# A change to a kernel

A Trainium2 kernel in raw Bass. Each change is traced through the code before it is run; then its result is given, and at the end why.

## The inputs

From the reference program:

~~~python
kernel_name = 'mk_flamingo_gated_d1_seqx_r8_5dbd93'
~~~

The reference program's inputs, by name, type and shape:

~~~text
x: float32 [8, 128, 256]
ctx_2048: float32 [8, 128, 256]
g_xattn: float32 [1]
g_ffn: float32 [1]
L0_xattn_ssm_kernel: float32 [16, 256]
L0_xattn_D: float32 [16]
L0_ffn_w_norm: float32 [256]
L0_ffn_w_router: float32 [256, 32]
L0_ffn_w_gate: float32 [32, 256, 176]
L0_ffn_w_up: float32 [32, 256, 176]
L0_ffn_w_down: float32 [32, 176, 256]
L0_ffn_sw_gate: float32 [256, 704]
L0_ffn_sw_up: float32 [256, 704]
L0_ffn_sw_down: float32 [704, 256]
L0_ffn_w_shared_gate: float32 [256, 1]
~~~

## The kernel

This version passes the check below. Parts that the changes do not touch are left out, as marked.

~~~python
import concourse.bass as bass
from concourse import mybir
from contextlib import ExitStack
F32, F32R, BF16, I32, U32 = mybir.dt.float32, mybir.dt.float32r, mybir.dt.bfloat16, mybir.dt.int32, mybir.dt.uint32
ALU, ACT, AX = mybir.AluOpType, mybir.ActivationFunctionType, mybir.AxisListType
def build(nc, x, ctx, g_xattn, g_ffn, ker, skip, w_norm, w_router, w_gate, w_up, w_down, sw_gate, sw_up,
          sw_down, w_sgate, out, filt_dram, slots_dram, yexp_dram):
    B, P, L = x.shape
    NHEAD = ker.shape[0]
    HD = P // NHEAD
    E, D, F = w_gate.shape
    FS = sw_gate.shape[1]
    TOPK, CAP = 4, 128
    EPS_LN, EPS_RMS = 1e-5, 1e-6
    GB = 2
    G = B // GB
    NB = L // P
    GC = NHEAD * GB * HD
    QH = 4
    UNITS = NB * NHEAD // QH
    HALF = F // 2
    NS = FS // F
    NR = E + 1
    RW, RX = 4, 2
    UN = 2 * RW
    FIRST = 6
    FILL = 2
    ZROWS = E * CAP // P
    SKIP_ROW = 8192.0
    with ExitStack() as es:
        sb = lambda name, shape, dt=F32: es.enter_context(nc.sbuf_tensor(name, shape, dt))
        sem = lambda name: es.enter_context(nc.semaphore(name))
        bank = [es.enter_context(nc.psum_tensor(f"bank{i}", [P, 512], F32)) for i in range(8)]
        ident = sb("ident", [P, P])
        before = sb("before", [P, P], BF16)
# ... lines 36 to 43 left out
        wnc = sb("wnc", [P, 2])
        wr = sb("wr", [P, 2, NR])
        wsg = sb("wsg", [P, 2])
        x_sb = sb("x_sb", [P, B, L])
# ... lines 48 to 54 left out
        kv = sb("kv", [P, 2, NB, NHEAD, GB * HD * HD])
        prod = sb("prod", [P, 3, 512])
        oT = sb("oT", [P, 2, NB, GC])
        stats2 = sb("stats2", [P, GB, 6])
        mv2 = sb("mv2", [P, GB, 2])
        rv_in = sb("rv_in", [P, 2, GB])
        rv_sd = sb("rv_sd", [P, 2, GB])
        rv = sb("rv", [P, 2, GB])
        z_bias, b_scale, b_bias, b_gain = (sb(n, [P, GB]) for n in ("z_bias", "b_scale", "b_bias", "b_gain"))
        z = sb("z", [P, B, D])
        xnT = sb("xnT", [P, B, 2, P])
        zeros = sb("zeros", [P, D])
        top = sb("top", [P, GB, 8])
        topi = sb("topi", [P, GB, 8], U32)
        arg = sb("arg", [P, B, NR + TOPK])
        onehot = sb("onehot", [P, GB, TOPK, E])
        chosen = sb("chosen", [P, B, E], BF16)
        pick = sb("pick", [P, GB, TOPK, E])
        posc, dropf = (sb(n, [P, GB, TOPK]) for n in ("posc", "dropf"))
        pos, kept, rowf, wtmp = (sb(n, [P, B, TOPK]) for n in ("pos", "kept", "rowf", "wtmp"))
        sumr, rsum, den, rden = (sb(n, [P, B]) for n in ("sumr", "rsum", "den", "rden"))
        row_put = sb("row_put", [P, B * TOPK], I32)
        row_get = sb("row_get", [P, B * TOPK], I32)
        w_tok = sb("w_tok", [P, B, TOPK])
        w_sh = sb("w_sh", [P, B])
        sgu = [sb(n, [P, 2, 2, FS], F32R) for n in ("sgu_hi", "sgu_lo")]
        sdn = [sb(n, [HALF, NS, 2, D], F32R) for n in ("sdn_hi", "sdn_lo")]
        xs = [sb(n, [P, 2, 2, P], F32R) for n in ("xs_hi", "xs_lo")]
        aS = [sb(n, [HALF, 2, 2, P], F32R) for n in ("aS_hi", "aS_lo")]
        wgu = sb("wgu", [P, 2 * RW, 2, 2, F])
        wdn = sb("wdn", [HALF, 2 * RW, 2, D])
        act_g = sb("act_g", [P, 2, F])
        act_u = sb("act_u", [P, 2, F])
        ex = arg
        with ExitStack() as first_use:
            early = lambda name, shape: first_use.enter_context(nc.sbuf_tensor(name, shape, F32))
# ... lines 91 to 102 left out
        aT = toep_flat[0:HALF, 4 * RX * D + 4 * P:4 * RX * D + 8 * P].rearrange("p (u c t) -> p u c t", u=2, c=2)
        back = kv[:].rearrange("p g m h n -> p (g m h n)")[:, 0:B * TOPK * D].rearrange("p (t k d) -> p t k d", t=B, k=TOPK)
        def sems(names):
            return [sem(n) for n in names.split()]
        in_filt, in_gates, in_small, in_shared, filt_out, slots_zeroed, rows_put, out_done = sems(
            "in_filt in_gates in_small in_shared filt_out slots_zeroed rows_put out_done")
        in_ctx = [sem(f"in_ctx{g}") for g in range(G)]
        in_x = [sem(f"in_x{g}") for g in range(G)]
        in_toep = [sem(f"in_toep{i}") for i in range(NHEAD // QH)]
        in_w = [sem(f"in_w{i}") for i in range(RW)]
        in_xe = [sem(f"in_xe{i}") for i in range(RX)]
        y_out = [sem(f"y_out{i}") for i in range(RX)]
        in_back = [sem(f"in_back{i}") for i in range(2)]
        pool_step, consts, filt_ready, tanh_ready, gate_ready, wr_ready, split_hi, split_lo = sems(
            "pool_step consts filt_ready tanh_ready gate_ready wr_ready split_hi split_lo")
        dve_step, ve_ready, sd_ready, rq_ready, rev_ready, q_ready, t_in, t_out = sems(
            "dve_step ve_ready sd_ready rq_ready rev_ready q_ready t_in t_out")
        kv_ready, kv0_ready, unit_done, unit_read, oT_ready, oT_out = sems("kv_ready kv0_ready unit_done unit_read oT_ready oT_out")
        rv_ask, rv_got, norm_ready, gain_ready, z_ready, base_ready, xnT_out, xnT_ready, logits_done, arg_ready, ex_ready = sems(
            "rv_ask rv_got norm_ready gain_ready z_ready base_ready xnT_out xnT_ready logits_done arg_ready ex_ready")
        chosen_ready, rank_done, route_ready = sems("chosen_ready rank_done route_ready")
        xt_done, x_hi, x_lo, w_hi, w_lo, gu_done, silu_done, a_ready, at_done, at_ready, dn_done, y_ready = sems(
            "xt_done x_hi x_lo w_hi w_lo gu_done silu_done a_ready at_done at_ready dn_done y_ready")
        xs_hi_ready, xs_ready, sgu_done, ssilu_done, sa_ready, sat_done, sat_hi, sat_ready, sdn_done, sy_read = sems(
            "xs_hi_ready xs_ready sgu_done ssilu_done sa_ready sat_done sat_hi sat_ready sdn_done sy_read")
        added, tile_ready = sems("added tile_ready")
        B_OUT = bank[2]
        B_XT = bank[7]
        B_LOG = B_RANK = bank[3]
        UB = [bank[0], bank[1], bank[4], bank[5], bank[6]]
        MORE = UNITS * G // 2
        unit_bank = lambda v: UB[v % 4] if v < MORE else UB[(v - MORE) % 5]
        last_user = lambda v: v - 4 if v < MORE + 4 else v - 5
        prep_bank = lambda g, n: bank[2 + 4 * (g % 2) + n]
        def after(eng, semaphore, count, least):
            if not isinstance(count, int) or count >= least:
                eng.wait_ge(semaphore, count)
        block = es.enter_context(nc.Block())
        def w_load(eng, pair, slot):
            two = lambda w: w.rearrange("(n e) r f -> n e r f", e=2)[bass.ds(pair, 1)].rearrange(
                "n e (p c) f -> p (n e) (c f)", c=2)
            eng.dma_start(wgu[:, 2 * slot:2 * slot + 2, 0].rearrange("p e c f -> p e (c f)"), two(w_gate)).then_inc(in_w[slot], 16)
            eng.dma_start(wgu[:, 2 * slot:2 * slot + 2, 1].rearrange("p e c f -> p e (c f)"), two(w_up)).then_inc(in_w[slot], 16)
            eng.dma_start(wdn[:, 2 * slot:2 * slot + 2].rearrange("p e c f -> p e (c f)"), two(w_down)).then_inc(in_w[slot], 16)
        pair_rows = lambda t, pair: t.rearrange("(n e c) d -> n c e d", e=2, c=CAP)[bass.ds(pair, 1)].rearrange(
            "n c e d -> c (n e) d")
        @block.sync
        def _(sp):
# ... lines 151 to 175 left out
            sp.dma_start(slots_dram.rearrange("(p r) d -> p r d", r=ZROWS),
                         zeros[:].unsqueeze(1).broadcast_to((P, ZROWS, D))).then_inc(slots_zeroed, 16)
            sp.wait_ge(split_lo, 2)
            for pair in range(RW):
                w_load(sp, pair, pair)
            sp.wait_ge(rows_put, 16 * B * TOPK)
            def load_rows(pair, slot):
                sp.dma_start(xe[:, 2 * slot:2 * slot + 2], pair_rows(slots_dram, pair)).then_inc(in_xe[slot], 16)
            for pair in range(RX):
                load_rows(pair, pair)
            def pair_step(t, u, load_x=True, load_w=True, store=True):
                if load_x:
                    sp.wait_ge(xt_done, t * 2 + 2)
                    load_rows(t + 2, u % RX)
                if load_w:
                    sp.wait_ge(dn_done, t * 2)
                    w_load(sp, t + RW - 1, (u + RW - 1) % RW)
                if store:
                    n = (u + 1) % RX
                    sp.wait_ge(y_ready, t * 2)
                    sp.dma_start(pair_rows(yexp_dram, t - 1), ye[:, 2 * n:2 * n + 2]).then_inc(y_out[n], 16)
            NP = E // 2
# ... lines 198 to 203 left out
            def store_tile(t):
                sp.dma_start(out[bass.ds(t, 1)].rearrange("o p n -> p (o n)"),
                             x_sb[:, bass.ds(t, 1)].rearrange("p o n -> p (o n)")).then_inc(out_done, 16)
# ... lines 207 to 212 left out
        def products(eng, g, hh, done):
            for m in range(NB):
                half = cT[:, g % 2, m, hh * GC // 2:(hh + 1) * GC // 2].rearrange("p (n i) -> p n i", i=HD)
                n = GC // 2 // HD
                eng.tensor_tensor(
                    kv[:, g % 2, m, hh * NHEAD // 2:(hh + 1) * NHEAD // 2].rearrange("p h (b j i) -> p (h b) j i", b=GB, j=HD),
                    half.unsqueeze(3).broadcast_to((P, n, HD, HD)),
                    half.unsqueeze(2).broadcast_to((P, n, HD, HD)), ALU.mult).then_inc(done, 1)
        @block.gpsimd
        def _(pool):
# ... lines 223 to 233 left out
            def group_products(g, halves):
                pool.wait_ge(t_out, 4 * g + 2)
                if g >= 2:
                    pool.wait_ge(unit_done, UNITS * (g - 1))
                for hh in halves:
                    products(nc.gpsimd, g, hh, kv_ready)
            def scatter(p):
                pool.wait_ge(route_ready, p + 1)
                for b in range(GB * p, GB * (p + 1)):
                    for k in range(TOPK):
                        c = b * TOPK + k
                        nc.gpsimd.indirect_dma_start(
                            slots_dram, bass.IndirectOffsetOnAxis(ap=row_put[:, c:c + 1], axis=0), z[:, b, :], None,
                            bounds_check=E * CAP - 1, oob_is_err=False).then_inc(rows_put, 16)
            group_products(0, (1,))
            group_products(1, (0, 1))
            group_products(2, (0, 1))
            pool.wait_ge(split_hi, 1)
            nc.gpsimd.tensor_tensor(sgu[1][:].rearrange("p n c f -> p (n c f)"), sgu_raw.rearrange("p n c f -> p (n c f)"),
                                    sgu[0][:].rearrange("p n c f -> p (n c f)").bitcast(F32), ALU.subtract).then_inc(split_lo, 1)
            group_products(3, (0, 1))
            pool.wait_ge(split_hi, 2)
            nc.gpsimd.tensor_tensor(sdn[1][:].rearrange("p s c d -> p (s c d)"), sdn_raw.rearrange("p s c d -> p (s c d)"),
                                    sdn[0][:].rearrange("p s c d -> p (s c d)").bitcast(F32), ALU.subtract).then_inc(split_lo, 1)
            pool.wait_ge(slots_zeroed, 16)
            for p in range(G):
                scatter(p)
            with pool.Fori(0, E // UN) as i:
                for u in range(UN):
                    pool.wait_ge(w_hi, i * UN + (u + 1))
                    nc.gpsimd.tensor_tensor(gu_parts[1][:, u % 2].rearrange("p n c f -> p (n c f)"),
                                            wgu[:, u].rearrange("p n c f -> p (n c f)"),
                                            gu_parts[0][:, u % 2].rearrange("p n c f -> p (n c f)").bitcast(F32), ALU.subtract).then_inc(w_lo, 1)
            for n in range(RX):
                pool.wait_ge(y_out[n], 16 * (E // 2 // RX))
            for t in range(B):
                if t >= 2:
                    pool.wait_ge(in_back[t % 2], 16 * TOPK * (t // 2))
                for k in range(TOPK):
                    c = t * TOPK + k
                    nc.gpsimd.indirect_dma_start(back[:, t, k], None, yexp_dram, bass.IndirectOffsetOnAxis(
                        ap=row_get[:, c:c + 1], axis=0)).then_inc(in_back[t % 2], 16)
        @block.scalar
        def _(act):
            A = nc.scalar.activation
            act.dma_start(skip_sb[:], skip.rearrange("(h o) -> h o", o=1)).then_inc(in_filt, 16)
            def reverse(g):
                act.wait_ge(in_ctx[g], 16)
                if g >= 2:
                    act.wait_ge(t_in, 2 * (g - 2) + 1)
                A(ctx_rev[:, g % 2].rearrange("p b m t -> p (b m) t"),
                  ctx_sb[:, GB * g:GB * (g + 1)].rearrange("p b (m t) -> p (b m) t", m=NB)[:, :, ::-1], ACT.Copy).then_inc(rev_ready, 1)
            def root(n, gs):
                act.wait_ge(ve_ready, n)
                A(sd[:, gs], ve[:, gs], ACT.Sqrt).then_inc(sd_ready, 1)
            def normalise(g):
                act.wait_ge(rq_ready, 2 if g else 1)
                if g >= 2:
                    act.wait_ge(t_in, 2 * (g - 1))
                for j in range(GB):
                    b = GB * g + j
                    A(q_sb[:, g % 2, j], x_sb[:, b], ACT.Identity, bias=nbq[:, b:b + 1], scale=rq[:, b:b + 1]).then_inc(q_ready, 1)
            def transposed_out(g, n):
                act.wait_ge(t_in, 2 * g + n + 1)
                if g >= 2 and n == 0:
                    act.wait_ge(kv_ready, 4 * (g - 1) - 2)
                    act.wait_ge(kv0_ready, NB)
                dst = qT[:, g] if n else cT[:, g % 2]
                hb = QH * HD if n else HD
                for m in range(NB):
                    A(dst[:, m].rearrange("p (h b i) -> p b h i", b=GB, i=hb),
                      prep_bank(g, n)[:, m * GB * P:(m + 1) * GB * P].rearrange("p (b h i) -> p b h i", b=GB, i=hb),
                      ACT.Copy).then_inc(t_out, 1)
            act.wait_ge(dve_step, 1)
            A(primed[:], filt_pad[:, 0:1], ACT.Sqrt)
# ... lines 309 to 328 left out
            act.wait_ge(in_shared, 48)
            A(sgu[0][:].rearrange("p n c f -> p (n c f)"), sgu_raw.rearrange("p n c f -> p (n c f)"), ACT.Copy).then_inc(split_hi, 1)
            A(sdn[0][:].rearrange("p s c d -> p (s c d)"), sdn_raw.rearrange("p s c d -> p (s c d)"), ACT.Copy).then_inc(split_hi, 1)
            act.wait_ge(in_small, 16 * 3)
            A(wr[:, :, E], wsg[:], ACT.Copy).then_inc(wr_ready, 1)
            def roots(p):
                act.wait_ge(rv_ask, 2 * (p + 1))
                A(rv_sd[:], rv_in[:], ACT.Sqrt).then_inc(rv_got, 1)
            def rows(p):
                act.wait_ge(norm_ready, p + 1)
                for j in range(GB):
                    A(z[:, GB * p + j], B_OUT[:, j * L:(j + 1) * L], ACT.Identity, bias=z_bias[:, j:j + 1],
                      scale=rv[:, 1, j:j + 1]).then_inc(z_ready, 1)
            def base(p):
                act.wait_ge(gain_ready, 2 * (p + 1))
                for j in range(GB):
                    A(x_sb[:, GB * p + j], B_OUT[:, j * L:(j + 1) * L], ACT.Identity, bias=b_bias[:, j:j + 1],
                      scale=b_scale[:, j:j + 1]).then_inc(base_ready, 1)
            def rows_T_out(p):
                act.wait_ge(xnT_out, p + 1)
                for c in range(2):
                    A(xnT[:, GB * p:GB * (p + 1), c], B_XT[:].rearrange("p (b c t) -> p b c t", b=GB, c=2)[:, :, c], ACT.Copy,
                      scale=wnc[:, c:c + 1]).then_inc(xnT_ready, 1)
            def exps():
                act.wait_ge(arg_ready, G)
                A(ex[:], arg[:], ACT.Exp).then_inc(ex_ready, 1)
            def stage(t, u):
                after(act, sgu_done, NS * (t - 1), NS)
                A(xs[0][:, u].rearrange("p c t -> p (c t)"), xnT[:, bass.ds(t, 1)].rearrange("p o c t -> p (o c t)"),
                  ACT.Copy).then_inc(xs_hi_ready, 1)
            def sh_silu(v, u):
                act.wait_ge(sgu_done, v + 1)
                after(act, sa_ready, v - 1, 1)
                A(act_g[:, u], bank[u][:, 0:F], ACT.Silu).then_inc(ssilu_done, 1)
            def sh_aT(v, u):
                act.wait_ge(sat_done, v + 1)
                after(act, sdn_done, v - 1, 1)
                A(aS[0][:, u].rearrange("p c t -> p (c t)"), bank[4 + u][0:HALF, 0:2 * P], ACT.Copy).then_inc(sat_hi, 1)
            def ex_w(e, pair, n):
                slot = n // 2
                if n % 2 == 0:
                    act.wait_ge(in_w[slot], (pair - slot) * (48 // RW) + 48)
                after(act, gu_done, e - 1, 1)
                A(gu_parts[0][:, n % 2].rearrange("p n c f -> p (n c f)"), wgu[:, n].rearrange("p n c f -> p (n c f)"),
                  ACT.Copy).then_inc(w_hi, 1)
            for p in range(G - 1):
                if p == G - 2:
                    stage(0, 0)
                    stage(1, 1)
                roots(p)
                rows(p)
                if p < G - 2:
                    base(p)
                rows_T_out(p)
                if p == G - 2:
                    base(p)
            roots(G - 1)
            rows(G - 1)
            rows_T_out(G - 1)
            sh_silu(0, 0)
            base(G - 1)
            for v in range(1, FILL * NS):
                sh_silu(v, v % 2)
                sh_aT(v - 1, 1 - v % 2)
                if v == NS + 1:
                    stage(FILL, FILL % 2)
                if v in (NS, NS + 2):
                    ex_w((v - NS) // 2, 0, (v - NS) // 2)
            stage(FILL + 1, (FILL + 1) % 2)
            sh_aT(FILL * NS - 1, 1)
            exps()
            def ex_xT(e, u):
                act.wait_ge(xt_done, e + 1)
                after(act, gu_done, e - 1, 1)
                for c in range(2):
                    A(xT_parts[0][:, u, c], bank[2 + u][:, c * P:(c + 1) * P], ACT.Copy, scale=wnc[:, c:c + 1]).then_inc(x_hi, 1)
            def ex_silu(e, u):
                act.wait_ge(gu_done, e + 1)
                if isinstance(e, int) and e < 2:
                    act.wait_ge(sa_ready, FILL * NS)
                else:
                    act.wait_ge(a_ready, e - 1)
                A(act_g[:, u], bank[u][:, 0:F], ACT.Silu).then_inc(silu_done, 1)
            def ex_y(e, pair, n):
                act.wait_ge(dn_done, e + 1)
                slot = n // 2
                after(act, y_out[slot], (pair - slot) * (16 // RX), 1)
                A(ye[:, n], bank[6 + n % 2][:, 0:D], ACT.Copy).then_inc(y_ready, 1)
            def ex_step(t, pair, c, xt=True, gu=True, w=True, y=True):
                if xt:
                    ex_xT(t + 1, (c + 1) % 2)
                if gu:
                    ex_silu(t, c % 2)
                if w:
                    ex_w(t + 2, pair + 1, (c + 2) % UN)
                if y:
                    ex_y(t - 2, pair - 1, (c - 2) % (2 * RX))
# ... lines 426 to 440 left out
            def sh_tile(t, par, more):
                for s in range(NS):
                    sh_silu(t * NS + s, s % 2)
                    sh_aT(t * NS + (s - 1), (s + 1) % 2)
                    if s == 0 and more:
                        stage(t + 1, 1 - par)
# ... lines 447 to 452 left out
        def _(dve):
            V = nc.vector
            steps = [0]
            def step(ins):
                steps[0] += 1
                ins.then_inc(dve_step, 1)
            def settle():
                dve.wait_ge(dve_step, steps[0])
            step(V.memset(filt_pad[:, 0:P], 0.0))
            settle()
            dve.wait_ge(in_filt, 32)
            V.tensor_tensor(filt_pad[:, P:P + 1], filt_pad[:, P:P + 1], skip_sb[:], ALU.add).then_inc(filt_ready, 1)
            def q_stats(g):
                dve.wait_ge(in_x[g], 16)
                for b in range(GB * g, GB * (g + 1)):
                    step(V.bn_stats(stats[:, b], x_sb[:, b]))
            def q_ask(first, last):
                gs = slice(GB * first, GB * (last + 1))
                settle()
                for b in range(gs.start, gs.stop):
                    step(V.bn_aggr(mv[:, b], stats[:, b]))
                settle()
                V.tensor_scalar(ve[:, gs], mv[:, gs, 1], EPS_LN, None, ALU.add).then_inc(ve_ready, 1)
            def q_scales(n, first, last):
                gs = slice(GB * first, GB * (last + 1))
                dve.wait_ge(sd_ready, n)
                step(V.reciprocal(rq[:, gs], sd[:, gs]))
                settle()
                V.scalar_tensor_tensor(out=nbq[:, gs], in0=mv[:, gs, 0], scalar=-1.0, in1=rq[:, gs], op0=ALU.mult,
                                       op1=ALU.mult).then_inc(rq_ready, 1)
            def unit_mul(g, n):
                hq, lb = n // NB, n % NB
# ... lines 485 to 492 left out
                V.tensor_tensor(prod[:, v % 3].rearrange("p (n j i) -> p n j i", j=HD, i=HD),
                                unit_bank(v)[:].rearrange("p (n j i) -> p n j i", j=HD, i=HD),
                                q.unsqueeze(2).broadcast_to((P, ncols, HD, HD)), ALU.mult).then_inc(unit_read, 1)
            def unit_sum(g, n):
                hq, lb = n // NB, n % NB
                v = UNITS * g + n
                dve.wait_ge(unit_read, v + 1)
                V.tensor_reduce(oT[:, g % 2, lb].rearrange("p (b n) -> p b n", b=GB)[:, :, hq * QH * HD:(hq + 1) * QH * HD],
                                prod[:, v % 3].rearrange("p (b n i) -> p b n i", b=GB, i=HD), AX.X, ALU.add).then_inc(oT_ready, 1)
            def out_stats(p):
                dve.wait_ge(oT_out, p + 1)
                for j in range(GB):
                    step(V.bn_stats(stats2[:, j], B_OUT[:, j * L:(j + 1) * L]))
                settle()
                for j in range(GB):
                    step(V.bn_aggr(mv2[:, j], stats2[:, j]))
                settle()
                V.tensor_scalar(rv_in[:, 0], mv2[:, :, 1], EPS_LN, None, ALU.add).then_inc(rv_ask, 1)
                V.tensor_scalar(rv_in[:, 1], mv2[:, :, 1], 1.0 + EPS_RMS, EPS_LN * EPS_RMS, ALU.mult, ALU.add).then_inc(rv_ask, 1)
            def norms(p):
                dve.wait_ge(rv_got, p + 1)
                if p:
                    dve.wait_ge(base_ready, GB * p)
                step(V.reciprocal(rv[:], rv_sd[:]))
                settle()
                V.scalar_tensor_tensor(out=z_bias[:], in0=mv2[:, :, 0], scalar=-1.0, in1=rv[:, 1], op0=ALU.mult,
                                       op1=ALU.mult).then_inc(norm_ready, 1)
                if p == 0:
                    dve.wait_ge(tanh_ready, 1)
                step(V.tensor_scalar(b_gain[:], rv[:, 0], tanh_g[:, 1:2], None, ALU.mult))
                settle()
                V.tensor_scalar(b_scale[:], b_gain[:], 1.0, None, ALU.add).then_inc(gain_ready, 1)
                V.scalar_tensor_tensor(out=b_bias[:], in0=mv2[:, :, 0], scalar=-1.0, in1=b_gain[:], op0=ALU.mult,
                                       op1=ALU.mult).then_inc(gain_ready, 1)
            def choose(p):
                dve.wait_ge(logits_done, p + 1)
                ps = slice(GB * p, GB * (p + 1))
                log = B_LOG[:, 0:GB * 64].rearrange("p (b n) -> p b n", b=GB)
                for j in range(GB):
                    step(V.max(top[:, j], log[:, j, 0:E]))
                settle()
                for j in range(GB):
                    step(V.max_index(topi[:, j], top[:, j], log[:, j, 0:E]))
                step(V.tensor_tensor(arg[:, ps, 0:E], log[:, :, 0:E], top[:, :, 0:1].broadcast_to((P, GB, E)), ALU.subtract))
                step(V.tensor_scalar(arg[:, ps, E:NR], log[:, :, E:NR], -1.0, None, ALU.mult))
                V.tensor_tensor(arg[:, ps, NR:], top[:, :, 0:TOPK], top[:, :, 0:1].broadcast_to((P, GB, TOPK)),
                                ALU.subtract).then_inc(arg_ready, 1)
                settle()
                step(V.tensor_tensor(onehot[:], expert_no[:].unsqueeze(1).unsqueeze(1).broadcast_to((P, GB, TOPK, E)),
                                     topi[:, :, 0:TOPK].unsqueeze(3).broadcast_to((P, GB, TOPK, E)), ALU.is_equal))
                settle()
                with nc.allow_low_precision(reason="counts of at most one"):
                    V.tensor_reduce(chosen[:, ps], onehot[:].rearrange("p b k e -> p b e k"), AX.X, ALU.add).then_inc(chosen_ready, 1)
            def place(p):
                dve.wait_ge(rank_done, p + 1)
                ps = slice(GB * p, GB * (p + 1))
                rank = B_RANK[:, 0:GB * 64].rearrange("p (b n) -> p b n", b=GB)
                step(V.tensor_tensor(pick[:], onehot[:], rank[:, :, 0:E].unsqueeze(2).broadcast_to((P, GB, TOPK, E)), ALU.mult))
                settle()
                step(V.tensor_reduce(pos[:, ps], pick[:], AX.X, ALU.add))
                settle()
                step(V.tensor_scalar(posc[:], pos[:, ps], float(CAP - 1), None, ALU.min))
                step(V.tensor_scalar(dropf[:], pos[:, ps], float(CAP), SKIP_ROW, ALU.is_ge, ALU.mult))
                settle()
                step(V.scalar_tensor_tensor(out=rowf[:, ps], in0=topi[:, :, 0:TOPK], scalar=float(CAP), in1=posc[:],
                                            op0=ALU.mult, op1=ALU.add))
                settle()
                V.tensor_tensor(row_put[:, GB * TOPK * p:GB * TOPK * (p + 1)].rearrange("p (b k) -> p b k", b=GB), rowf[:, ps],
                                dropf[:], ALU.add).then_inc(route_ready, 1)
            def weights():
                step(V.tensor_copy(row_get[:].rearrange("p (b k) -> p b k", b=B), rowf[:]))
                step(V.tensor_scalar(kept[:], pos[:], float(CAP), None, ALU.is_lt))
                dve.wait_ge(ex_ready, 1)
                step(V.tensor_reduce(sumr[:], ex[:, :, 0:E], AX.X, ALU.add))
                step(V.tensor_scalar(den[:], ex[:, :, E], 1.0, None, ALU.add))
                settle()
                step(V.scalar_tensor_tensor(out=wtmp[:], in0=ex[:, :, NR:], scalar=tanh_g[:, 1:2], in1=kept[:], op0=ALU.mult, op1=ALU.mult))
                step(V.reciprocal(rsum[:], sumr[:]))
                step(V.reciprocal(rden[:], den[:]))
                settle()
                step(V.tensor_scalar(w_sh[:], rden[:], tanh_g[:, 1:2], None, ALU.mult))
                step(V.tensor_tensor(w_tok[:], wtmp[:], rsum[:].unsqueeze(2).broadcast_to((P, B, TOPK)), ALU.mult))
                settle()
            def stage_lo(t, u):
                dve.wait_ge(xs_hi_ready, t + 1)
                V.tensor_tensor(xs[1][:, u].rearrange("p c t -> p (c t)"), xnT[:, bass.ds(t, 1)].rearrange("p o c t -> p (o c t)"),
                                xs[0][:, u].rearrange("p c t -> p (c t)").bitcast(F32), ALU.subtract).then_inc(xs_ready, 1)
            def sh_mul(v, u):
                dve.wait_ge(ssilu_done, v + 1)
                after(dve, sat_done, v - 1, 1)
                V.tensor_tensor(act_u[:, u], act_g[:, u], bank[u][:, F:2 * F], ALU.mult).then_inc(sa_ready, 1)
            def sh_aT(v, u):
                dve.wait_ge(sat_hi, v + 1)
                V.tensor_tensor(aS[1][:, u].rearrange("p c t -> p (c t)"), bank[4 + u][0:HALF, 0:2 * P],
                                aS[0][:, u].rearrange("p c t -> p (c t)").bitcast(F32), ALU.subtract).then_inc(sat_ready, 1)
            def sh_y(t, u):
                dve.wait_ge(sdn_done, t * NS + NS)
                row = x_sb[:, bass.ds(t, 1)].rearrange("p o n -> p (o n)")
                V.scalar_tensor_tensor(out=row, in0=bank[6 + u][:, 0:D], scalar=w_sh[:, bass.ds(t, 1)], in1=row,
                                       op0=ALU.mult, op1=ALU.add).then_inc(sy_read, 1)
            def ex_xT(e, u):
                dve.wait_ge(x_hi, e * 2 + 2)
                for c in range(2):
                    V.scalar_tensor_tensor(out=xT_parts[1][:, u, c], in0=bank[2 + u][:, c * P:(c + 1) * P], scalar=wnc[:, c:c + 1],
                                           in1=xT_parts[0][:, u, c].bitcast(F32), op0=ALU.mult, op1=ALU.subtract).then_inc(x_lo, 1)
            q_stats(0)
            q_ask(0, 0)
# ... lines 600 to 604 left out
            for g in range(G):
                for n in range(UNITS):
# ... lines 607 to 614 left out
                    if g == 0 and n == 6:
                        dve.wait_ge(tanh_ready, 1)
                        V.tensor_scalar(gate_ident[:], ident[:], tanh_g[:, 0:1], None, ALU.mult).then_inc(gate_ready, 1)
                    if g >= 2 and n == 1:
                        place(g - 2)
# ... lines 620 to 626 left out
                        stage_lo(0, 0)
                        stage_lo(1, 1)
            unit_sum(G - 1, UNITS - 1)
            place(G - 2)
            out_stats(G - 1)
            norms(G - 1)
            choose(G - 1)
            sh_mul(0, 0)
            place(G - 1)
            for v in range(1, FILL * NS):
                sh_mul(v, v % 2)
                sh_aT(v - 1, 1 - v % 2)
                if v == NS + 1:
                    stage_lo(FILL, FILL % 2)
            stage_lo(FILL + 1, (FILL + 1) % 2)
            sh_aT(FILL * NS - 1, 1)
            ex_xT(0, 0)
            ex_xT(1, 1)
            weights()
            dve.wait_ge(base_ready, GB * G)
            for t in range(FILL):
                sh_y(t, t % 2)
            def ex_mul(e, u):
                dve.wait_ge(silu_done, e + 1)
                after(dve, at_done, e - 1, 1)
                V.tensor_tensor(act_u[:, u], act_g[:, u], bank[u][:, F:2 * F], ALU.mult).then_inc(a_ready, 1)
            def ex_aT(e, u):
                dve.wait_ge(at_done, e + 1)
                after(dve, dn_done, e - 1, 1)
                V.tensor_copy(aT[:, u].rearrange("p c t -> p (c t)"), bank[4 + u][0:HALF, 0:2 * P]).then_inc(at_ready, 1)
# ... lines 657 to 670 left out
            ex_aT(E - 1, 1)
            def add_row(t, u, k, count=None):
                if k == 0:
                    dve.wait_ge(in_back[u], (t - u) * (16 * TOPK // 2) + 16 * TOPK)
                    if not isinstance(t, int) or t < B - 1:
                        dve.wait_ge(sy_read, t + 1)
                else:
                    dve.wait_ge(added, t * (TOPK - 1) + k if count is None else count)
                row = x_sb[:, bass.ds(t, 1)].rearrange("p o n -> p (o n)")
                last = k == TOPK - 1 and not (isinstance(t, int) and t == B - 1)
                V.scalar_tensor_tensor(out=row, in0=back[:, bass.ds(t, 1), k].rearrange("p o n -> p (o n)"),
                                       scalar=w_tok[:, bass.ds(t, 1), k:k + 1].rearrange("p o k -> p (o k)"),
                                       in1=row, op0=ALU.mult, op1=ALU.add).then_inc(tile_ready if last else added, 1)
            def sh_tile(t, par, more, adds):
                for s in range(NS):
                    sh_mul(t * NS + s, s % 2)
                    sh_aT(t * NS + (s - 1), (s + 1) % 2)
                    if s == 0 and more:
                        stage_lo(t + 1, 1 - par)
                    if s == 1:
                        sh_y(t - 1, 1 - par)
                    adds(s)
            LOOPED = B - FILL - 2
            count_added = [LOOPED * (TOPK - 1)]
            row_done = {}
            def add_late(t, k):
                add_row(t, t % 2, k, row_done.get(t))
                if k < TOPK - 1 or t == B - 1:
                    count_added[0] += 1
                row_done[t] = count_added[0]
            LATE = [[(LOOPED, 0), (LOOPED + 1, 0)]] + [
                [(LOOPED, k), (LOOPED + 1, k), (LOOPED + 2, k - 1)] for k in range(1, TOPK)]
            sh_mul(FILL * NS, 0)
            for s in range(1, NS):
# ... lines 705 to 720 left out
        def _(pe):
            T = nc.tensor
            pe.wait_ge(consts, 4)
            def prepare_T(g, n):
                pe.wait_ge(q_ready, GB * (g + 1)) if n else pe.wait_ge(rev_ready, g + 1)
                if g >= 2:
                    pe.wait_ge(t_out, 4 * (g - 2) + 2 * (n + 1))
                for m in range(NB):
                    for j in range(GB):
                        src = q_sb[:, g % 2, j, m * P:(m + 1) * P] if n else ctx_rev[:, g % 2, j, m]
                        last = T.transpose(prep_bank(g, n)[:, (m * GB + j) * P:(m * GB + j + 1) * P], src, ident[:])
                last.then_inc(t_in, 1)
# ... lines 733 to 738 left out
                    pe.wait_ge(in_toep[hq], 16)
                else:
                    pe.wait_ge(kv_ready, NB * (2 * g + second))
                if last_user(v) >= 0 and v != MORE + 4:
                    pe.wait_ge(unit_read, last_user(v) + 1)
                for h in range(QH):
                    head = hq * QH + h
                    for m in range(lb + 1):
                        o = unit_bank(v)[:].rearrange("p (b h n) -> p b h n", b=GB, h=QH)[:, :, h]
                        last = T.matmul(o, toep[:, head, (lb - m) * P:(lb - m + 1) * P],
                                        kv[:, g % 2, m, head].rearrange("p (b n) -> p b n", b=GB), start=(m == 0), stop=(m == lb))
                last.then_inc(unit_done, 1)
            def out_T(p):
                if p == 0:
                    pe.wait_ge(t_out, 4 * G)
                    pe.wait_ge(gate_ready, 1)
                else:
                    pe.wait_ge(base_ready, GB * p)
                T.matmul(B_OUT[:], ident[:], x_sb[:, GB * p:GB * (p + 1)].rearrange("p b l -> p (b l)"), start=True, stop=False)
                pe.wait_ge(oT_ready, UNITS * (p + 1))
                for j in range(GB):
                    for lb in range(NB):
                        last = T.matmul(B_OUT[:, (j * NB + lb) * P:(j * NB + lb + 1) * P],
                                        oT[:, p % 2, lb, j * P:(j + 1) * P], gate_ident[:], start=False,
                                        stop=(j == GB - 1 and lb == NB - 1))
                last.then_inc(oT_out, 1)
            def rows_T(p):
                pe.wait_ge(z_ready, GB * (p + 1))
                for j in range(GB):
                    for c in range(2):
                        last = T.transpose(B_XT[:, (j * 2 + c) * P:(j * 2 + c + 1) * P],
                                           z[:, GB * p + j].rearrange("p (d c) -> p c d", c=2)[:, c], ident[:])
                last.then_inc(xnT_out, 1)
            def logits(p):
                pe.wait_ge(xnT_ready, 2 * (p + 1))
                pe.wait_ge(wr_ready, 1)
                if p:
                    pe.wait_ge(route_ready, p)
                for j in range(GB):
                    for c in range(2):
                        last = T.matmul(B_LOG[:, j * 64:j * 64 + NR], xnT[:, GB * p + j, c], wr[:, c], start=(c == 0), stop=(c == 1))
                last.then_inc(logits_done, 1)
            def ranks(p):
                pe.wait_ge(chosen_ready, p + 1)
                for j in range(GB):
                    b = GB * p + j
                    o = B_RANK[:, j * 64:j * 64 + E]
                    for s in range(b):
                        T.matmul(o, ones[:], chosen[:, s], start=(s == 0), stop=False)
                    last = T.matmul(o, before[:], chosen[:, b], start=(b == 0), stop=True)
                last.then_inc(rank_done, 1)
            PARTS = ((0, 0), (0, 1), (1, 0))
            def sh_gu(v, u, par, s):
                after(pe, sa_ready, v - 1, 1)
                for c in range(2):
                    for n, (a, w) in enumerate(PARTS):
                        last = T.matmul(bank[u][:, 0:2 * F].rearrange("p (n f) -> p n f", n=2), xs[a][:, par, c],
                                        sgu[w][:, :, c, s * F:(s + 1) * F], start=(c == 0 and n == 0), stop=(c == 1 and n == 2))
                last.then_inc(sgu_done, 1)
            def sh_at(v, u):
                pe.wait_ge(sa_ready, v + 1)
                after(pe, sat_ready, v - 1, 1)
                for c in range(2):
                    last = T.transpose(bank[4 + u][0:HALF, c * P:(c + 1) * P],
                                       act_u[:, u].rearrange("p (f c) -> p c f", c=2)[:, c], ident[:])
                last.then_inc(sat_done, 1)
            def sh_dn(t, v, u, par, s):
                pe.wait_ge(sat_ready, v + 1)
                if s == 0:
                    after(pe, sy_read, t - 1, 1)
                for c in range(2):
                    for n, (a, w) in enumerate(PARTS):
                        last = T.matmul(bank[6 + par][:, 0:D], aS[a][:, u, c], sdn[w][:, s, c], start=(s == 0 and c == 0 and n == 0),
                                        stop=(s == NS - 1 and c == 1 and n == 2))
                last.then_inc(sdn_done, 1)
            def sh_unit(t, par, s, first, between=()):
# ... lines 815 to 817 left out
                sh_gu(v, s % 2, par, s)
                for step in between:
                    step(G - 1)
                if s >= 1 or not first:
                    sh_at(v - 1, (s - 1) % 2)
# ... lines 823 to 826 left out
            def sh_end(t, par):
                v = (t + 1) * NS
                sh_dn(t, v - 2, 0, par, NS - 2)
                sh_at(v - 1, 1)
                sh_dn(t, v - 1, 1, par, NS - 1)
# ... lines 832 to 834 left out
            for g in range(G):
                for n in range(UNITS):
# ... lines 837 to 840 left out
                    if g == 0 and n == 6:
                        prepare_T(2, 1)
                        prepare_T(3, 0)
                    if g == 1 and n == 0:
                        prepare_T(3, 1)
                    if g >= 2 and n == 1:
                        rows_T(g - 2)
                    if g >= 2 and n == 2:
                        logits(g - 2)
                    if g >= 2 and n == 3:
                        ranks(g - 2)
                    if g and n == 3:
                        out_T(g - 1)
            rows_T(G - 2)
            logits(G - 2)
            ranks(G - 2)
            out_T(G - 1)
            pe.wait_ge(split_lo, 2)
            pe.wait_ge(unit_read, UNITS * G)
            sh_unit(0, 0, 0, True)
            sh_unit(0, 0, 1, True, between=(rows_T, logits, ranks))
            for v in range(2, FILL * NS):
                sh_unit(v // NS, v // NS % 2, v % NS, v < NS)
            sh_end(FILL - 1, (FILL - 1) % 2)
            def ex_xt(e, pair, n):
                slot = n // 2
                if n % 2 == 0:
                    pe.wait_ge(in_xe[slot], (pair - slot) * (16 // RX) + 16)
                after(pe, x_lo, e * 2 - 2, 1)
                for c in range(2):
                    last = T.transpose(bank[2 + n % 2][:, c * P:(c + 1) * P], xe[:, n].rearrange("p (d c) -> p c d", c=2)[:, c], ident[:])
                last.then_inc(xt_done, 1)
# ... lines 873 to 885 left out
            def ex_at(e, n):
                u = n % 2
                pe.wait_ge(a_ready, e + 1)
                if isinstance(e, int) and e < 2:
                    pe.wait_ge(sat_ready, FILL * NS)
                else:
                    pe.wait_ge(at_ready, e - 1)
                for c in range(2):
                    last = T.transpose(bank[4 + u][0:HALF, c * P:(c + 1) * P],
                                       act_u[:, u].rearrange("p (f c) -> p c f", c=2)[:, c], ident[:])
                last.then_inc(at_done, 1)
            def ex_dn(e, n):
                u = n % 2
                pe.wait_ge(at_ready, e + 1)
                if isinstance(e, int) and e < 2:
                    pe.wait_ge(sy_read, FILL)
                else:
                    pe.wait_ge(y_ready, e - 1)
                for c in range(2):
                    last = T.matmul(bank[6 + u][:, 0:D], aT[:, u, c], wdn[:, n, c], start=(c == 0), stop=(c == 1))
                last.then_inc(dn_done, 1)
            def ex_step(t, pair, c):
                if not isinstance(t, int) or t + 1 < E:
                    ex_xt(t + 1, pair + (c % 2), (c + 1) % (2 * RX))
                if not isinstance(t, int) or t < E:
                    ex_gu(t, c)
                if not isinstance(t, int) or t >= 2:
                    ex_dn(t - 2, (c - 2) % UN)
                if not isinstance(t, int) or 1 <= t <= E:
                    ex_at(t - 1, (c - 1) % UN)
# ... lines 916 to 937 left out
_INS = ["x", "ctx_2048", "g_xattn", "g_ffn", "L0_xattn_ssm_kernel", "L0_xattn_D", "L0_ffn_w_norm", "L0_ffn_w_router",
        "L0_ffn_w_gate", "L0_ffn_w_up", "L0_ffn_w_down", "L0_ffn_sw_gate", "L0_ffn_sw_up", "L0_ffn_sw_down",
        "L0_ffn_w_shared_gate"]
def kernel(**inputs):
# ... lines 942 to 948 left out
    for name in _INS:
        a = np.ascontiguousarray(inputs[name])
        arrays[f"in_{name}"] = a
        args.append(nc.dram_tensor(f"in_{name}", a.shape, f32, kind="ExternalInput").ap())
# ... lines 953 to 955 left out
    out = nc.dram_tensor("out", x.shape, f32, kind="ExternalOutput").ap()
    filt = nc.dram_tensor("filt_scratch", (heads, 128 + taps), f32).ap()
    slots = nc.dram_tensor("slots_scratch", (experts * 128, width), f32).ap()
    yexp = nc.dram_tensor("yexp_scratch", (experts * 128, width), f32).ap()
# ... lines 960 to 963 left out
~~~

## The check

Each version is built for the chip and then run in the instruction-level simulator with its race detector on. The run must end, and the outputs must be finite and agree with the reference within bounds. A version can fail by a data race, a semaphore race, a deadlock, NaN or inf, wrong values, a read of memory that it has not written, or a refusal by the build. The simulator fills memory that was never written with NaN and refuses most reads of bytes that still belong to an earlier tile. The race detector takes semaphore waits and drains, with what follows from them, as order. Queue order serves between TensorE's matmuls and transposes, except in the row-tile case below; on another engine it does not order a compute instruction's write after an earlier compute instruction's read, whatever the distance. It also counts as data races, when nothing orders them, two engines on one PSUM bank and 32-partition quadrant, reads included; two matmuls from different row tiles of one tiling mode into one bank and quadrant; and two Pool instructions in which different Q7 cores both read or both write the same 16 partitions, the cores being counted from each operand's start partition. A wait on an engine's compute instruction covers its earlier compute instructions. Most reads of SBUF or PSUM bytes last written under another tensor's name are refused, padding included.

## Change 1, to the kernel above

~~~diff
--- before.py
+++ after.py
@@ -64,14 +64,14 @@
         z = sb("z", [P, B, D])
         xnT = sb("xnT", [P, B, 2, P])
         zeros = sb("zeros", [P, D])
-        top = sb("top", [P, GB, 8])
-        topi = sb("topi", [P, GB, 8], U32)
+        top = sb("top", [P, B, 8])
+        topi = sb("topi", [P, B, 8], U32)
         arg = sb("arg", [P, B, NR + TOPK])
         onehot = sb("onehot", [P, GB, TOPK, E])
         chosen = sb("chosen", [P, B, E], BF16)
         pick = sb("pick", [P, GB, TOPK, E])
-        posc, dropf = (sb(n, [P, GB, TOPK]) for n in ("posc", "dropf"))
-        pos, kept, rowf, wtmp = (sb(n, [P, B, TOPK]) for n in ("pos", "kept", "rowf", "wtmp"))
+        rowf, dropf = (sb(n, [P, GB, TOPK]) for n in ("rowf", "dropf"))
+        pos, posc, kept, wtmp = (sb(n, [P, B, TOPK]) for n in ("pos", "posc", "kept", "wtmp"))
         sumr, rsum, den, rden = (sb(n, [P, B]) for n in ("sumr", "rsum", "den", "rden"))
         row_put = sb("row_put", [P, B * TOPK], I32)
         row_get = sb("row_get", [P, B * TOPK], I32)
@@ -350,7 +350,7 @@
                     A(xnT[:, GB * p:GB * (p + 1), c], B_XT[:].rearrange("p (b c t) -> p b c t", b=GB, c=2)[:, :, c], ACT.Copy,
                       scale=wnc[:, c:c + 1]).then_inc(xnT_ready, 1)
             def exps():
-                act.wait_ge(arg_ready, G)
+                act.wait_ge(arg_ready, 3)
                 A(ex[:], arg[:], ACT.Exp).then_inc(ex_ready, 1)
             def stage(t, u):
                 after(act, sgu_done, NS * (t - 1), NS)
@@ -529,17 +529,14 @@
                 ps = slice(GB * p, GB * (p + 1))
                 log = B_LOG[:, 0:GB * 64].rearrange("p (b n) -> p b n", b=GB)
                 for j in range(GB):
-                    step(V.max(top[:, j], log[:, j, 0:E]))
-                settle()
-                for j in range(GB):
-                    step(V.max_index(topi[:, j], top[:, j], log[:, j, 0:E]))
-                step(V.tensor_tensor(arg[:, ps, 0:E], log[:, :, 0:E], top[:, :, 0:1].broadcast_to((P, GB, E)), ALU.subtract))
-                step(V.tensor_scalar(arg[:, ps, E:NR], log[:, :, E:NR], -1.0, None, ALU.mult))
-                V.tensor_tensor(arg[:, ps, NR:], top[:, :, 0:TOPK], top[:, :, 0:1].broadcast_to((P, GB, TOPK)),
-                                ALU.subtract).then_inc(arg_ready, 1)
+                    step(V.max(top[:, GB * p + j], log[:, j, 0:E]))
+                step(V.tensor_copy(arg[:, ps, 0:NR], log[:, :, 0:NR]))
+                settle()
+                for j in range(GB):
+                    step(V.max_index(topi[:, GB * p + j], top[:, GB * p + j], log[:, j, 0:E]))
                 settle()
                 step(V.tensor_tensor(onehot[:], expert_no[:].unsqueeze(1).unsqueeze(1).broadcast_to((P, GB, TOPK, E)),
-                                     topi[:, :, 0:TOPK].unsqueeze(3).broadcast_to((P, GB, TOPK, E)), ALU.is_equal))
+                                     topi[:, ps, 0:TOPK].unsqueeze(3).broadcast_to((P, GB, TOPK, E)), ALU.is_equal))
                 settle()
                 with nc.allow_low_precision(reason="counts of at most one"):
                     V.tensor_reduce(chosen[:, ps], onehot[:].rearrange("p b k e -> p b e k"), AX.X, ALU.add).then_inc(chosen_ready, 1)
@@ -551,17 +548,23 @@
                 settle()
                 step(V.tensor_reduce(pos[:, ps], pick[:], AX.X, ALU.add))
                 settle()
-                step(V.tensor_scalar(posc[:], pos[:, ps], float(CAP - 1), None, ALU.min))
+                step(V.scalar_tensor_tensor(out=rowf[:], in0=topi[:, ps, 0:TOPK], scalar=float(CAP), in1=pos[:, ps],
+                                            op0=ALU.mult, op1=ALU.add))
                 step(V.tensor_scalar(dropf[:], pos[:, ps], float(CAP), SKIP_ROW, ALU.is_ge, ALU.mult))
                 settle()
-                step(V.scalar_tensor_tensor(out=rowf[:, ps], in0=topi[:, :, 0:TOPK], scalar=float(CAP), in1=posc[:],
-                                            op0=ALU.mult, op1=ALU.add))
-                settle()
-                V.tensor_tensor(row_put[:, GB * TOPK * p:GB * TOPK * (p + 1)].rearrange("p (b k) -> p b k", b=GB), rowf[:, ps],
+                V.tensor_tensor(row_put[:, GB * TOPK * p:GB * TOPK * (p + 1)].rearrange("p (b k) -> p b k", b=GB), rowf[:],
                                 dropf[:], ALU.add).then_inc(route_ready, 1)
+            def arguments():
+                V.tensor_tensor(arg[:, :, 0:E], arg[:, :, 0:E], top[:, :, 0:1].broadcast_to((P, B, E)), ALU.subtract).then_inc(arg_ready, 1)
+                V.tensor_scalar(arg[:, :, E:NR], arg[:, :, E:NR], -1.0, None, ALU.mult).then_inc(arg_ready, 1)
+                V.tensor_tensor(arg[:, :, NR:], top[:, :, 0:TOPK], top[:, :, 0:1].broadcast_to((P, B, TOPK)),
+                                ALU.subtract).then_inc(arg_ready, 1)
             def weights():
-                step(V.tensor_copy(row_get[:].rearrange("p (b k) -> p b k", b=B), rowf[:]))
+                step(V.tensor_scalar(posc[:], pos[:], float(CAP - 1), None, ALU.min))
                 step(V.tensor_scalar(kept[:], pos[:], float(CAP), None, ALU.is_lt))
+                settle()
+                step(V.scalar_tensor_tensor(out=row_get[:].rearrange("p (b k) -> p b k", b=B), in0=topi[:, :, 0:TOPK],
+                                            scalar=float(CAP), in1=posc[:], op0=ALU.mult, op1=ALU.add))
                 dve.wait_ge(ex_ready, 1)
                 step(V.tensor_reduce(sumr[:], ex[:, :, 0:E], AX.X, ALU.add))
                 step(V.tensor_scalar(den[:], ex[:, :, E], 1.0, None, ALU.add))
@@ -636,6 +639,8 @@
             for v in range(1, FILL * NS):
                 sh_mul(v, v % 2)
                 sh_aT(v - 1, 1 - v % 2)
+                if v == 2:
+                    arguments()
                 if v == NS + 1:
                     stage_lo(FILL, FILL % 2)
             stage_lo(FILL + 1, (FILL + 1) % 2)
@@ -748,13 +753,15 @@
                         last = T.matmul(o, toep[:, head, (lb - m) * P:(lb - m + 1) * P],
                                         kv[:, g % 2, m, head].rearrange("p (b n) -> p b n", b=GB), start=(m == 0), stop=(m == lb))
                 last.then_inc(unit_done, 1)
-            def out_T(p):
+            def out_x(p):
                 if p == 0:
                     pe.wait_ge(t_out, 4 * G)
-                    pe.wait_ge(gate_ready, 1)
                 else:
                     pe.wait_ge(base_ready, GB * p)
                 T.matmul(B_OUT[:], ident[:], x_sb[:, GB * p:GB * (p + 1)].rearrange("p b l -> p (b l)"), start=True, stop=False)
+            def out_T(p):
+                if p == 0:
+                    pe.wait_ge(gate_ready, 1)
                 pe.wait_ge(oT_ready, UNITS * (p + 1))
                 for j in range(GB):
                     for lb in range(NB):
@@ -850,9 +857,11 @@
                     if g >= 2 and n == 3:
                         ranks(g - 2)
                     if g and n == 3:
+                        out_x(g - 1)
                         out_T(g - 1)
             rows_T(G - 2)
             logits(G - 2)
+            out_x(G - 1)
             ranks(G - 2)
             out_T(G - 1)
             pe.wait_ge(split_lo, 2)
~~~

### Trace

1. The diff, hunk by hunk.
 - Buffers: `top`/`topi` go from [P,GB,8] to [P,B,8]. `rowf` shrinks to GB and `posc` grows to B.
 - `exps` waits `arg_ready` 3 instead of G.
 - `choose`: per-batch `top`/`topi` slots; raw logits copied from `B_LOG` (bank 3) into `arg[:, ps, 0:NR]`; the three argument operations leave.
 - `place`: `rowf` from `topi` and unclamped `pos`; clamp removed; one settle fewer.
 - New `arguments()`: three in-place or fresh writes of `arg`, each incrementing `arg_ready`.
 - `weights`: clamp, settle, `row_get` (I32) computed directly.
 - DVE calls `arguments()` at v == 2.
 - PE: `out_T` splits into `out_x` (bank 2, start=True) and `out_T`; the `gate_ready` wait moves after the x matmul; `out_x(G-1)` precedes `ranks(G-2)`.

2. Sizes. `group_products(3, ...)` and the G loops fit G = 4, so B = 8. `top` and `topi` each grow by 6*8*4 = 192 bytes. `posc` grows by 96 and `rowf` shrinks by 96. Net growth is 384 bytes per partition. The whole total cannot be formed because many allocations are left out, so a small residual risk stays.

3. `choose` ordering. Does `max_index` read a settled `top`? The two `V.max` and the `tensor_copy` are steps, and `settle()` follows before `max_index`. `topi` is settled before `onehot`. The `tensor_copy` is PSUM to SBUF in fp32, which VectorE may do. Its write is `arg[:, 2p:2p+2, 0:NR]`, disjoint for p = 0..3.

4. Does PE overwrite bank 3 while DVE still reads logits? `ranks(p)` waits `chosen_ready` p+1, incremented by the reduce issued after two settles that cover the copy, `V.max` and `max_index`. Closed by `pe.wait_ge(chosen_ready, p + 1)`. The next `logits(p+1)` waits `route_ready` p+1, after `place(p)` settled its `pick` read of the ranks.

5. `rowf` is now shared across p. `place(p)` reads it in the `row_put` instruction, which increments `route_ready` and not `dve_step`; does `place(p+1)` overwrite it unordered? For p+1 = 1: `place(1)` begins with `dve.wait_ge(rank_done, 2)`. That increment comes from `ranks(1)`, issued on PE after `logits(1)`, which executed `pe.wait_ge(route_ready, 1)`. So `row_put` of p = 0 is complete. For p+1 = 3: `rank_done` 4 comes from `ranks(3)` in `between=(rows_T, logits, ranks)`, after `logits(3)` waited `route_ready` 3. The write-after-read is closed through PE, for `dropf` and `rowf` alike. The middle trip, p+1 = 2, goes the same way through `route_ready` 2.

6. Inside `place`, `rowf` and `dropf` both read `pos` after its settle, and do not read each other. The following settle covers both before `row_put`. The removed settle guarded only `posc` before `rowf`, a dependence that no longer exists.

7. Values of `row_put`. For pos < 128, `posc` equalled `pos`, so the row is unchanged. For pos >= 128, the sum is topi*128 + pos + 8192. The log stride of 64 columns holds NR = E+1, so E <= 63 and E*CAP <= 8064. Every dropped row exceeds `bounds_check=E * CAP - 1`, and `oob_is_err=False` skips it. The numbers are far below 2^24, exact in fp32.

8. `arguments()`. It runs after `choose(G-1)`, whose settles finish all `top` and `arg` columns 0:NR. The three outputs are columns 0:E, E:NR and NR:, mutually disjoint; the first two have identical input and output patterns. Their waits on earlier writes are already satisfied by the `settle()` calls of `choose`, so missing step increments do no harm. Both SBUF inputs start at partition 0. Columns NR: are written for all B before `Exp`, so no unwritten byte reaches it.

9. `arg_ready`: does count 3 mean all? Exactly three increments exist in the printed code, all from `arguments()`, in DVE order. `act.wait_ge(arg_ready, 3)` therefore covers all three writes, and the old per-p increment is gone. `exps` writes `ex`, the same buffer, after them. Later DVE reads follow `ex_ready` 1.

10. Could v == 2 fail to occur, or cycle with ACT? `ex_w` is placed at v = NS and NS+2 inside range(1, 2*NS), and the loop's expert 1 load needs NS+2 < 2*NS, so NS >= 3 and v = 2 exists. `arguments()` itself waits on nothing. ACT reaches `exps()` only after its fill loop, which DVE feeds without needing `ex_ready`. No cycle.

11. `weights`. `posc` and `kept` are steps from settled `pos`; the new settle precedes the `row_get` instruction. `topi` of all 8 batches has been written under its own name and is never overwritten now. The result is topi*128 + min(pos,127), the old value. Output I32 from fp32 arithmetic is as legal here as in `row_put`. The final settle covers `row_get`. Is Pool's gather ordered? Pool waits `y_out`, whose last stores follow `y_ready`, `dn_done`, `at_ready` and thus DVE work issued after that final settle. Closed.

12. `out_x(G-1)` before `ranks(G-2)`: a deadlock? It waits `base_ready` GB*3 = 6, i.e. `base(2)` on ACT. That follows `rows_T_out(2)`, which needs `xnT_out` 3 from `rows_T(2)`, issued earlier on PE. It also needs `gain_ready` 6 from `norms(2)`. `rows_T(2)` already needs `rows(2)`, hence `norm_ready` 3 from the same `norms(2)`, whose two gain instructions then wait only on DVE itself (`tanh_ready` is for p = 0). Nothing there waits for `rank_done`. Lines 620 to 626 are left out, but this chain does not depend on them: `norms(2)` is already under way before `logits(2)` can run. DVE's `place(2)` waits for ranks afterwards. No cycle.

13. Bank 2 under the early `out_x(3)`: are readers finished? `base_ready` 6 comes after `rows(2)` and `base(2)` on ACT, and `rows(2)` followed `rv_got`, which followed the settled `out_stats(2)` reads. The open accumulation group is in bank 2 and `ranks(2)` writes bank 3; the Trainium skill's PSUM page says `first_mm` clears bits only in its own bank, so the group's partial sum survives. `x_sb` batches 6 and 7 are changed only by `base(3)`, after `oT_out` 4.

14. `out_x(0)` ahead of `gate_ready`: it reads `ident` and `x_sb`, and `t_out` 16 releases bank 2 from the preparations. `gate_ident` is read only in `out_T`, after `pe.wait_ge(gate_ready, 1)`. Left-out bodies of `unit`, `unit_mul`, `sh_unit`, `ex_gu` and `kernel` are not judged.

15. Weighing. No fault was found. The riskiest new access is the reuse of the GB-wide `rowf` in `place(p+1)` over the unstepped read of `place(p)`; `pe.wait_ge(route_ready, p)` in `logits`, followed by `rank_done`, closes it. What remains is 384 bytes of space and unseen lines. The forecast is a pass.

Verdict before the run: it passes the check (chance of passing: 92 in 100).

### Result

The version passed the check.

## Why change 1 passed

A near version failed with a data race:

~~~text
PsumBankConflict: PSUM bank conflict (core 0): Activation READ(bank3) and the earlier DVE READ(bank3) both use PSUM bank 3, partitions 0-31, and nothing orders them: the earlier instruction is DVE instruction #71 and engine Activation is only synchronized with DVE instructions through #66.
Prior Instruction I-1236 : DVE Max out=[dt.float32@top_set+8:[[64, 128], [1, 8]]] in=[dt.float32@bank3_set+64:[[512, 128], [1, 32]]]  update:S[dve_step]++1
Current Instruction I-609 : ACT Activation wait:S[logits_done]>=1 out=[dt.float32@arg_set:[[296, 128], [37, 2], [1, 33]]] in=[dt.float32@bank3_set:[[512, 128], [64, 2], [1, 33]], 0, 1, 0] func=ActivationFunctionType.Copy  update:S[logit_kept]++1
~~~

From that version to this one (the hunks that bear on the fault; 3 others are left out):

~~~diff
--- before.py
+++ after.py
@@ -350,8 +350,4 @@
                     A(xnT[:, GB * p:GB * (p + 1), c], B_XT[:].rearrange("p (b c t) -> p b c t", b=GB, c=2)[:, :, c], ACT.Copy,
                       scale=wnc[:, c:c + 1]).then_inc(xnT_ready, 1)
-            def keep_logits(p):
-                act.wait_ge(logits_done, p + 1)
-                A(arg[:, GB * p:GB * (p + 1), 0:NR], B_LOG[:, 0:GB * 64].rearrange("p (b n) -> p b n", b=GB)[:, :, 0:NR],
-                  ACT.Copy).then_inc(logit_kept, 1)
             def exps():
                 act.wait_ge(arg_ready, 3)
@@ -387,10 +383,8 @@
                 if p == G - 2:
                     base(p)
-                keep_logits(p)
             roots(G - 1)
             rows(G - 1)
             rows_T_out(G - 1)
             sh_silu(0, 0)
-            keep_logits(G - 1)
             base(G - 1)
             for v in range(1, FILL * NS):
@@ -537,4 +531,5 @@
                 for j in range(GB):
                     step(V.max(top[:, GB * p + j], log[:, j, 0:E]))
+                step(V.tensor_copy(arg[:, ps, 0:NR], log[:, :, 0:NR]))
                 settle()
                 for j in range(GB):
~~~

The easiest place to break was the saving of raw logits out of bank 3. The change does it with `step(V.tensor_copy(arg[:, ps, 0:NR], log[:, :, 0:NR]))`, on the same engine as `V.max` and `V.max_index`, so every reader of those logits is DVE. PE rewrites the bank in `ranks(p)` only after `pe.wait_ge(chosen_ready, p + 1)`, which follows the settles over all these reads.

The near version copied on ACT instead: `keep_logits(p)` waited only `logits_done`, the same semaphore that releases DVE's `V.max`. The message names exactly this pair, I-609 and I-1236, both reads of bank 3, with ACT synchronized with DVE only through #66, not #71. Its `logit_kept` increment comes only when the copy is complete, and DVE does not wait for it before `V.max`, so it can order later users but does not order these two readers.

The deciding rule is the check's: two engines on one bank and quadrant conflict, reads included. The Trainium skill's PSUM page says the same of the chip, `PSUM_COLLISION` with mostly wrong data for colliding readers. How the near version would behave on hardware was not run.

The trace in hindsight. The forecast was right. Steps 3 and 4 decided it: the copy is a DVE step, settled before `chosen_ready` lets PE rewrite bank 3. Step 13 says too much: `x_sb` batches 6 and 7 are not changed only by `base(3)`, since `sh_y` and `add_row` write them too; these come after `dve.wait_ge(base_ready, GB * G)`, so its conclusion stands. The trace never asked whether a second engine could read bank 3 beside `V.max`, and step 15 ranked the reuse of `rowf` as the riskiest access instead. The result settles the doubts over the 384 bytes, over `rowf` reuse through `route_ready`, and over the early `out_x(G-1)`. Step 12 touched left-out lines for where `norms(2)` is called, and step 14 set several bodies aside. The message's shapes give E = 32 and B = 8, which fit steps 2 and 7.

To carry over. When a change adds a copy out of a PSUM bank, list every engine that the same semaphore releases onto that bank and quadrant. A read on a second engine needs its own order against the first engine's reads, while a read on the same engine does not meet this conflict.
